# A change to a kernel

A Trainium2 kernel in raw Bass. Each change is traced through the code before it is run; then its result is given, and at the end why.

## The kernel

This version passes the check below. Parts that the changes do not touch are left out, as marked.

~~~python
# ... lines 1 to 4 stand in the diff
F32 = mybir.dt.float32
F32R = mybir.dt.float32r
ALU = mybir.AluOpType
ACT = mybir.ActivationFunctionType
AX = mybir.AxisListType
P = 128
D = 256
DK = D // P
EPS = 1e-5
BANK = 512
N_KEYS = 12544
TILES = N_KEYS // P
CHUNK_TILES = 4
CHUNK = CHUNK_TILES * P
TAIL_TILES = TILES % CHUNK_TILES
N_FULL = TILES // CHUNK_TILES
X0_HEADS = 16
X0_DK = 64
X0_DV = D // X0_HEADS
# ... lines 24 to 26 left out
A0_HEADS, A0_KV, A0_DH = 16, 4, 16
HID = 1024
# ... lines 29 to 34 stand in the diff
        self.sem, self.n = sem, 0
    def mark(self, inst):
        inst.then_inc(self.sem, 1)
        self.n += 1
        return (self.sem, self.n)
class Link:
    def __init__(self, sem, consumer, step=1):
        self.sem, self.consumer, self.step, self.n = sem, consumer, step, 0
    def sent_by(self, inst):
        inst.then_inc(self.sem, self.step)
    def wait(self):
        self.n += self.step
        self.consumer.wait_ge(self.sem, self.n)
# ... lines 48 to 51 left out
def build(nc, a, out):
    ctx = ExitStack()
    PE, AC, DV, GP, SP = nc.tensor, nc.scalar, nc.vector, nc.gpsimd, nc.sync
    def sb(name, shape, dt=F32, stack=ctx):
        return stack.enter_context(nc.sbuf_tensor(name, [P] + list(shape), dt))
    def sem(name):
        return ctx.enter_context(nc.semaphore(name))
    pe, ac, dv, gp = (Done(sem("s_" + n)) for n in ("pe", "act", "dve", "pool"))
    seen = {}
    def wait(eng, *points):
        for s, v in points:
            key = (id(eng), id(s))
            if seen.get(key, 0) < v:
                eng.wait_ge(s, v)
                seen[key] = v
    n_loads = [0]
    def load(dst, src, eng=SP):
        n_loads[0] += 1
        s = sem(f"s_load{n_loads[0]}")
        eng.dma_start(dst, src).then_inc(s, 16)
        return (s, 16)
    def settle(consumers):
        for eng, links in consumers.items():
# ... lines 75 to 79 left out
    ps = ctx.enter_context(nc.psum_tensor("ps", [P, 8, BANK], F32))
    ident = sb("ident", [P])
# ... lines 82 to 85 left out
    pos = sb("pos", [N_EXPERTS])
    pos99 = sb("pos99", [N_EXPERTS])
# ... lines 88 to 92 left out
    wait(GP, c0)
    GP.affine_select(out=ident[:, :], in_=ident[:, :], compare_op=ALU.not_equal, fill=1.0,
                     base=0, pattern=[[-1, P]], channel_multiplier=1)
    GP.affine_select(out=mask4[:, :], in_=mask4[:, :], compare_op=ALU.is_ge, fill=0.0,
                     base=0, pattern=[[-32, 4]], channel_multiplier=1)
    c1 = gp.mark(GP.affine_select(out=mask2[:, :], in_=mask2[:, :], compare_op=ALU.is_ge, fill=0.0,
                                  base=0, pattern=[[-64, 2]], channel_multiplier=1))
    wait(GP, c1)
    GP.affine_select(out=mask4[:, :], in_=mask4[:, :], compare_op=ALU.is_ge, fill=0.0,
                     base=31, pattern=[[32, 4]], channel_multiplier=-1)
    GP.affine_select(out=mask2[:, :], in_=mask2[:, :], compare_op=ALU.is_ge, fill=0.0,
                     base=63, pattern=[[64, 2]], channel_multiplier=-1)
# ... lines 105 to 110 left out
    xbuf = [sb("x_even", [D]), sb("x_odd", [D])]
    xn = sb("xn", [D])
    xnT = sb("xnT", [DK, P])
# ... lines 114 to 116 left out
    last = {"x": None, "xn_free": []}
# ... lines 118 to 124 stand in the diff
        readers[b] = []
        return b
# ... lines 127 to 130 left out
    def read_by(b, point, n=1):
        for i in range(n):
            readers[b + i].append(point)
    flip = [0]
    def copy_out(dst, src, banks, after, mul=None, eng=None):
        flip[0] += 1
        use_act = flip[0] % 2 if eng is None else eng == "act"
        if use_act:
            wait(AC, *after)
            i = AC.copy(dst, src) if mul is None else AC.mul(dst, src, mul)
            p = ac.mark(i)
        else:
            wait(DV, *after)
            i = (DV.tensor_copy(dst, src) if mul is None
                 else DV.tensor_scalar(dst, src, mul, None, ALU.mult))
            p = dv.mark(i)
        for b in banks:
            read_by(b, p)
        return p
    def matmuls(dst, pairs):
# ... lines 151 to 157 stand in the diff
        for i in range(0, len(blocks), per):
            part = blocks[i:i + per]
            b = next_bank()
            wait(PE, *after)
            for j, blk in enumerate(part):
                t = PE.transpose(ps[:, b, j * P:j * P + rows], blk, ident[0:rows, 0:rows])
# ... lines 164 to 171 stand in the diff
        s0 = dv.mark(DV.bn_stats(stat[:, 0:6], x[:, :]))
        wait(DV, s0)
        s1 = dv.mark(DV.bn_aggr(mv[:, :], stat[:, 0:6]))
        wait(DV, s1)
        s2 = dv.mark(DV.tensor_scalar(mv[:, 1:2], mv[:, 1:2], EPS, None, ALU.add))
        wait(GP, s2)
        s2 = gp.mark(GP.tensor_tensor(rstd[:, :], mv[:, 1:2], minus_half[:, :], ALU.pow))
        wait(DV, s2, *last["xn_free"])
        s3 = dv.mark(DV.tensor_scalar(xn[:, :], x[:, :], mv[:, 0:1], rstd[:, 0:1], ALU.subtract, ALU.mult))
        tp = transposed(lambda i, n: xnT[:, :, :], [xn[:, k * P:(k + 1) * P] for k in range(DK)], [s3])
        last["xn_free"] = tp
        return s3, tp
    def add_to_x(branch, after, banks=()):
        x, y = xbuf[state["x"]], xbuf[1 - state["x"]]
        wait(DV, *after)
        last["x"] = dv.mark(DV.tensor_tensor(y[:, :], x[:, :], branch, ALU.add))
        for b in banks:
            read_by(b, last["x"])
        state["x"] = 1 - state["x"]
# ... lines 191 to 196 stand in the diff
        SP.wait_ge(s, 16)
# ... lines 198 to 203 stand in the diff
        wk_hi, wk_lo = (sb(f"wk_{part}", [DK, X0_HEADS * X0_DK], F32R, st) for part in ("hi", "lo"))
# ... lines 205 to 210 left out
        ctx_free = Link(sem("s_ctx_free"), SP)
# ... lines 212 to 220 stand in the diff
        wk_in, wq_in = (a["L0_xattn_" + n].rearrange("(k p) n -> p k n", p=P) for n in ("wk", "wq"))
# ... lines 222 to 226 left out
        def split(hi, lo, w, cols, ld):
            wait(AC, ld)
            t = ac.mark(AC.copy(hi[:, :, cols], w[:, :, cols]))
            wait(DV, t, ld)
            return dv.mark(DV.tensor_tensor(lo[:, :, cols], w[:, :, cols], hi[:, :, cols], ALU.subtract))
        def queries(half, xnT_ok):
            b = next_bank()
            wait(PE, ld_wq[half], *xnT_ok)
# ... lines 235 to 239 left out
            scale, parts = float(X0_DK) ** -0.5, []
# ... lines 241 to 247 left out
            for rows, src, hs in parts:
                for dst in (top, low):
                    t = dv.mark(DV.scalar_tensor_tensor(out=q_lo[dst, hs, :], in0=src, scalar=scale,
# ... lines 251 to 262 stand in the diff
        dm = sb("dm", [X0_HEADS], stack=st)
# ... lines 264 to 269 stand in the diff
        init = gp.mark(GP.memset(vals[1][:, :, :, X0_DV:PADV], 1.0))
# ... lines 271 to 281 left out
        piece_from_dve = Link(sem("l_piece_from_dve"), PE)
# ... lines 283 to 285 left out
        out_kept = Link(sem("l_out_kept"), PE)
        alpha_ok = Link(sem("l_alpha_ok"), DV)
        self_dv = Link(sem("l_self_dv"), DV)
        S = lambda i: ps[:, 2 * i:2 * i + 2, :]
        T0, T1, K, O = (ps[:, b, :] for b in (4, 5, 6, 7))
        consumers = {
            PE: [to_turn, kept0, kept1, piece_from_act, piece_from_dve, k_kept, out_kept] + sem_ctx,
# ... lines 293 to 296 left out
        def k_products(slot, p, nt, K=K, free=False, wait_kept=True):
# ... lines 298 to 307 left out
        def k_high(p, nt, K=K):
# ... lines 309 to 312 left out
        def k_low(p, nt, K=K):
# ... lines 314 to 362 left out
        def exps(slot, p, nt):
            to_exp.wait()
            for j in range(2):
                i = AC.activation(probs[p % 2][:, j, 0:nt * P], S(p % 2)[:, j, 0:nt * P], ACT.Exp,
                                  bias=negm[slot][:, 2 * p + j:2 * p + j + 1], scale=1.0)
            to_turn.sent_by(i)
            if p == PAIRS - 1:
                alpha_ok.sent_by(AC.activation(alpha[:, :], dm[:, :], ACT.Exp))
# ... lines 371 to 398 left out
        def out_piece():
            for q in range(QUADS):
                m = PE.transpose(T0[:, q * P:(q + 1) * P], outT[:, q, :], ident[:, :])
            piece_to_dve.sent_by(m)
        def add_out():
            alpha_ok.wait()
            self_dv.sent_by(DV.tensor_tensor(acc[:, :, :], acc[:, :, :], bc(alpha[:, :], VW), ALU.mult))
            piece_to_dve.wait()
            self_dv.wait()
            piece_from_dve.sent_by(DV.tensor_tensor(
                acc[:, :, :], acc[:, :, :], T0.rearrange("p (h c) -> p h c", c=PADV)[:, :, 0:VW], ALU.add))
# ... lines 410 to 485 left out
        _, xnT_ok = layer_norm()
# ... lines 487 to 498 left out
        piece_from_dve.wait()
# ... lines 500 to 506 left out
        piece_from_dve.wait()
        v_piece(0, 1)
        keep_v(0, 1)
        for _ in key_banks[1:]:
            k_kept.wait()
        wait(PE, q_ok, init, *[r for b in range(8) for r in readers[b]])
# ... lines 513 to 516 left out
        load_chunk(0, 2)
# ... lines 518 to 523 stand in the diff
        with nc.Fori(0, n_loop) as i:
# ... lines 525 to 531 left out
        kept1.wait()
# ... lines 533 to 552 stand in the diff
    def softmax_heads(st, s_banks, n_heads, masked, after):
        banks = list(range(s_banks, s_banks + n_heads * P // BANK))
        per = BANK // P
# ... lines 556 to 635 stand in the diff
        wqT_f = wqT[:, :, :, :].rearrange("p k h c -> p k (h c)")
# ... lines 637 to 653 left out
        v_ok = copy_out(vp[:, :, 0:A0_DH], ps[:, bv, 0:KV].rearrange("p (g c) -> p g c", c=A0_DH), [bv],
                        [tv, zero], eng="act")
# ... lines 656 to 666 stand in the diff
            for j in range(G4):
# ... lines 668 to 672 left out
        b = next_bank()
# ... lines 674 to 713 stand in the diff
        h_ok = None
        for half in range(2):
# ... lines 716 to 722 left out
            for i in range(4):
                o = half * 4 + i
                wait(AC, ta)
                t = ac.mark(AC.activation(gate[:, o, :], ps[:, ba, i * P:(i + 1) * P], ACT.Silu,
                                          scale=scale[:, o:o + 1]))
                wait(DV, t, tb)
                h_ok = dv.mark(DV.scalar_tensor_tensor(
                    out=hT[0][:, o, :], in0=ps[:, bb, i * P:(i + 1) * P],
# ... lines 731 to 738 stand in the diff
                if o % 4 == 0:
# ... lines 740 to 742 left out
                if o % 4 == 3:
                    wait(AC, t)
                    for i in range(4):
                        q = o - 3 + i
                        s = (2 + n) * HB + q
# ... lines 748 to 754 stand in the diff
        y = sb("f_y", [D], stack=st)
        wait(DV, t, ld_s3)
# ... lines 757 to 789 stand in the diff
        w2_rows = a["L1_ffn_routed_w2"].rearrange("e (b p) n -> e p b n", p=P)
        sem_w = [Link(sem(f"s_expert{i}"), PE, 32) for i in range(E_UNROLL)]
# ... lines 792 to 798 stand in the diff
        scratch = sb("x1_scratch", [D], stack=st)
        const = sb("x1_const", [1], stack=st)
        wait(DV, enc_ok, ld_sim)
# ... lines 802 to 807 left out
        wait(DV, t, ld_bsim)
# ... lines 809 to 816 left out
        src = ps[:, b, 0:D].rearrange("p (k c) -> p k c", c=P)
# ... lines 818 to 828 left out
        acc = sb("x1_acc", [W], stack=st)
# ... lines 830 to 905 left out
        def step(n, last=N_FULL, free=False):
# ... lines 907 to 915 left out
        wait(PE, gT_ok, ones_in, init)
        wait(DV, init)
        wait(AC, init)
        for b in range(8):
            wait(PE, *readers[b])
# ... lines 921 to 939 left out
# ... lines 940 to 945 stand in the diff
# ... lines 946 to 952 left out
# ... lines 953 to 964 stand in the diff
# ... lines 965 to 968 left out
        t = ac.mark(AC.activation(small[:, 3:4], small[:, 1:2], ACT.Exp, bias=small[:, 2:3], scale=1.0))
# ... lines 970 to 975 stand in the diff
        t = matmuls(ps[:, b, D:W], [(weights[:, :], ones[:, 0:1])])
# ... lines 977 to 979 left out
# ... lines 980 to 985 stand in the diff
# ... lines 986 to 992 left out
# ... lines 993 to 1019 stand in the diff
        v = sb("a1_v", [HID], stack=st)
        q_ok, v_ok = [], []
        for half in range(2):
# ... lines 1023 to 1037 left out
        s0 = next_banks(4)
        after = []
        wait(PE, *q_ok)
        for o in range(HB):
# ... lines 1042 to 1057 stand in the diff
        for half in range(2):
# ... lines 1059 to 1069 left out
        b = next_bank()
# ... lines 1071 to 1101 stand in the diff
        n_t = [0]
# ... lines 1103 to 1160 stand in the diff
        r_dve = Link(sem("e_r_dve"), PE)
        y_full = Link(sem("e_y_full"), DV)
        y_kept = Link(sem("e_y_kept"), PE)
        w_free = Link(sem("e_w_free"), SP)
        consumers = {PE: [r_act, r_dve, y_kept] + sem_w, AC: [h_act], DV: [h_dve, y_full], SP: [w_free]}
        def up(n, w1, bias, free=False):
# ... lines 1167 to 1207 left out
            down(n, exp_w2[(n - 1) % E_UNROLL], comb[:, column(e)])
# ... lines 1209 to 1221 stand in the diff
        with nc.Fori(0, n_loop) as i:
# ... lines 1223 to 1226 left out
            settle(consumers)
# ... lines 1228 to 1237 stand in the diff
       "L0_ffn_h1_w", "L0_ffn_h1_s", "L0_ffn_h2_w", "L0_ffn_h2_s", "L0_ffn_w3_w", "L0_ffn_w3_s",
# ... lines 1239 to 1254 left out
~~~

## The check

Each version is built for the chip and then run in the instruction-level simulator with its race detector on. The run must end, and the outputs must be finite and agree with the reference within bounds. A version can fail by a data race, a semaphore race, a deadlock, NaN or inf, wrong values, a read of memory that it has not written, or a refusal by the build. The simulator fills memory that was never written with NaN and refuses most reads of bytes that still belong to an earlier tile.

## Change 1, to the kernel above

~~~diff
--- before.py
+++ after.py
@@ -1,4 +1,5 @@
 from contextlib import ExitStack
+from itertools import chain
 import concourse.bass as bass
 from concourse import mybir
 import numpy as np
@@ -29,6 +30,8 @@
 HB = HID // P
 A1_HEADS, A1_DH = 16, 64
 N_EXPERTS = 16
+SIDE = (4, 5, 5, 5, 6)
+SIDE1 = (4, 3, 3, 3, 3)
 E_UNROLL = 4
 class Done:
     def __init__(self, sem):
@@ -118,7 +121,10 @@
     state = {"x": 0}
     readers = {b: [] for b in range(8)}
     turn = [0]
+    busy = set()
     def next_bank():
+        while turn[0] % 8 in busy:
+            turn[0] += 1
         b = turn[0] % 8
         turn[0] += 1
         wait(PE, *readers[b])
@@ -151,7 +157,7 @@
         for i, (l, r) in enumerate(pairs):
             m = PE.matmul(dst, l, r, start=(i == 0), stop=(i == len(pairs) - 1))
         return pe.mark(m)
-    def transposed(dst, blocks, after):
+    def transposed(dst, blocks, after, eng=None):
         points = []
         per = BANK // P
         rows = blocks[0].shape[0]
@@ -164,8 +170,20 @@
             t = pe.mark(t)
             points.append(copy_out(dst(i, len(part)),
                                    ps[:, b, 0:len(part) * P].rearrange("p (n c) -> p n c", c=P)[:, :, 0:rows],
-                                   [b], [t]))
+                                   [b], [t], eng=eng))
         return points
+    def weight_T(ok, wT, w, n_out, n_in, ld, eng=None):
+        per = BANK // P
+        for k in range(n_in):
+            for i in range(0, n_out, per):
+                m = min(per, n_out - i)
+                ok += transposed(
+                    lambda _, n: wT[:, k, i * P:(i + n) * P].rearrange("p (n c) -> p n c", c=P),
+                    [w[:, o, k * P:(k + 1) * P] for o in range(i, i + m)], [ld], eng)
+                yield
+    def beside(work, n=10 ** 6):
+        for _ in zip(range(n), work):
+            pass
     def layer_norm():
         x = xbuf[state["x"]]
         wait(DV, last["x"])
@@ -191,6 +209,7 @@
     def bc(ap, n):
         return ap.unsqueeze(ap.ndim).to_broadcast(list(ap.shape) + [n])
     def finish():
+        layer0.close()
         wait(SP, last["x"])
         s = sem("s_out")
         SP.dma_start(out.rearrange("b s d -> (b s) d"), xbuf[state["x"]][:, :]).then_inc(s, 16)
@@ -198,6 +217,15 @@
         ctx.close()
     ld_x = load(xbuf[0][:, :], a["x"].rearrange("b s d -> (b s) d"))
     last["x"] = ld_x
+    KV = A0_KV * A0_DH
+    layer0 = ExitStack()
+    a0_wq = sb("a0_wq", [DK, D], stack=layer0)
+    a0_wk = sb("a0_wk", [D], stack=layer0)
+    a0_wv = sb("a0_wv", [D], stack=layer0)
+    a0_wo = sb("a0_wo", [DK, D], stack=layer0)
+    f_w1, f_w2 = sb("f_w1", [HB, D], stack=layer0), sb("f_w2", [HB, D], stack=layer0)
+    f_w3 = sb("f_w3", [DK, HID], stack=layer0)
+    f_h1 = sb("f_h1", [HB, HID], stack=layer0)
     ctx_rows = a["ctx_1024"].rearrange("b s d -> (b s) d")
     st = ExitStack()
     with st:
@@ -212,9 +240,14 @@
         def load_ctx(slot, rows, nt):
             sem_ctx[slot].sent_by(SP.dma_start(ctx_nat[slot][:, 0:nt, :],
                                               rows.rearrange("(p t) d -> p t d", t=nt)))
-        wq = sb("x0_wq", [DK, X0_HEADS * X0_DK], stack=st)
-        wk = sb("x0_wk", [DK, X0_HEADS * X0_DK], stack=st)
-        wv = sb("x0_wv", [DK, D], stack=st)
+        keys = sb("keys", [X0_HEADS, CHUNK], F32R, st)
+        raw = ExitStack()
+        wq = sb("x0_wq", [DK, X0_HEADS * X0_DK], stack=raw)
+        wk = sb("x0_wk", [DK, X0_HEADS * X0_DK], stack=raw)
+        wv = sb("x0_wv", [DK, D], stack=raw)
+        raw.close()
+        probs = [sb(f"probs{i}", [2, CHUNK], stack=st) for i in range(2)]
+        probsT = [sb(f"probsT{i}", [4, CHUNK], stack=st) for i in range(2)]
         tail_rows = TAIL_TILES * P
         full_chunks = ctx_rows[tail_rows:N_KEYS, :].rearrange("(c p t) d -> c p t d", p=P, t=CHUNK_TILES)
         halves = [slice(n * BANK, (n + 1) * BANK) for n in range(2)]
@@ -251,12 +284,9 @@
                                                         in1=q_hi[rows, hs, :], op0=ALU.mult, op1=ALU.subtract))
             read_by(b, t)
             return t
-        keys = sb("keys", [X0_HEADS, CHUNK], F32R, st)
         ctxT_hi = [sb(f"ctxT_hi{i}", [DK, CHUNK], F32R, st) for i in range(2)]
         ctxT_lo = [sb(f"ctxT_lo{i}", [DK, CHUNK], F32R, st) for i in range(2)]
         vals = [sb(f"vals{i}", [CHUNK_TILES, X0_HEADS, PADV], stack=st) for i in range(2)]
-        probs = [sb(f"probs{i}", [2, CHUNK], stack=st) for i in range(2)]
-        probsT = [sb(f"probsT{i}", [4, CHUNK], stack=st) for i in range(2)]
         outT = sb("outT", [QUADS, P], stack=st)
         negm = [sb(f"negm{i}", [X0_HEADS], stack=st) for i in range(2)]
         negc = sb("negc", [X0_HEADS], stack=st)
@@ -264,6 +294,8 @@
         alpha = sb("alpha", [X0_HEADS], stack=st)
         VW = X0_DV + 1
         acc = sb("acc", [X0_HEADS, VW], stack=st)
+        den = sb("x0_den", [X0_HEADS], stack=st)
+        y = sb("x0_y", [X0_HEADS, X0_DV], stack=st)
         GP.memset(negm[1][:, :], 3e38)
         GP.memset(acc[:, :, :], 0.0)
         GP.memset(vals[0][:, :, :, X0_DV:PADV], 1.0)
@@ -518,6 +550,13 @@
         load_chunk(1, 3)
         chunk(0, TAIL_TILES, 0, 2)
         load_chunk(0, 4)
+        ld_a0 = [load(a0_wq[:, :, :], a["L0_attn_Wq"].rearrange("(k p) n -> p k n", p=P)),
+                 load(a0_wk[0:KV, :], a["L0_attn_Wk"]),
+                 load(a0_wv[0:KV, :], a["L0_attn_Wv"]),
+                 load(a0_wo[:, :, :], a["L0_attn_Wo"].rearrange("(k p) n -> p k n", p=P))]
+        ld_w1, ld_w2, ld_w3, ld_h1 = [
+            load(w[:, :, :], a[n].rearrange("(b p) i -> p b i", p=P))
+            for w, n in ((f_w1, "L0_ffn_w1_w"), (f_w2, "L0_ffn_w2_w"), (f_w3, "L0_ffn_w3_w"), (f_h1, "L0_ffn_h1_w"))]
         chunk(1, CHUNK_TILES, TAIL_TILES, 2)
         settle(consumers)
         n_loop = (N_FULL - 4) // 2
@@ -533,20 +572,7 @@
         for half in range(2):
             weighted(N_FULL % 2, QUADS - 1, CHUNK_TILES, half)
         keep_out()
-        out_kept.wait()
-        out_piece()
-        add_out()
-        piece_from_dve.wait()
-        DV.wait_ge(piece_from_dve.sem, piece_from_dve.n)
-        DV.wait_ge(piece_from_dve.sem, piece_from_dve.n)
-        den = sb("x0_den", [X0_HEADS], stack=st)
-        y = sb("x0_y", [X0_HEADS, X0_DV], stack=st)
-        t = dv.mark(DV.reciprocal(den[:, :], acc[:, :, X0_DV]))
-        wait(DV, t)
-        t = dv.mark(DV.tensor_tensor(y[:, :, :], acc[:, :, 0:X0_DV], bc(den[:, :], X0_DV), ALU.mult))
-        add_to_x(y[:, :, :].rearrange("p h c -> p (h c)"), [t])
-        for b in range(8):
-            readers[b] = [last["x"]]
+        phase1_read = pe.mark(PE.transpose(K[:, 0:P], ident[:, :], ident[:, :]))
     def join():
         for e in (PE, AC, DV, GP, SP):
             wait(e, *[(d.sem, d.n) for d in (pe, ac, dv, gp) if d.n])
@@ -556,80 +582,116 @@
         name = "sm1" if masked else "sm0"
         e = sb(name + "_e", [n_heads, P], stack=st)
         mx, sm = sb(name + "_max", [n_heads], stack=st), sb(name + "_sum", [n_heads], stack=st)
-        for n, b in enumerate(banks):
+        def exps(n):
+            b = banks[n]
             hs = slice(n * per, (n + 1) * per)
             src = ps[:, b, :].rearrange("p (h c) -> p h c", c=P)
             wait(DV, after[n])
             if masked:
-                t = copy_out(e[:, hs, :], src, [b], [after[n]], eng="act")
-                wait(GP, t)
-                t = gp.mark(GP.affine_select(out=e[:, hs, :], in_=e[:, hs, :], compare_op=ALU.is_ge,
-                                             fill=-1e10, base=0, pattern=[[0, per], [-1, P]],
-                                             channel_multiplier=1))
-                wait(DV, t)
+                wait(DV, in_mask[n])
                 src = e[:, hs, :]
             t = dv.mark(DV.tensor_reduce(mx[:, hs], src, AX.X, ALU.max))
             wait(DV, t)
             t = dv.mark(DV.tensor_tensor(e[:, hs, :], src, bc(mx[:, hs], P), ALU.subtract))
             read_by(b, t)
             wait(AC, t)
-            t = ac.mark(AC.activation(e[:, hs, :], e[:, hs, :], ACT.Exp))
-            wait(DV, t)
+            return ac.mark(AC.activation(e[:, hs, :], e[:, hs, :], ACT.Exp))
+        in_mask = []
+        for n, b in enumerate(banks if masked else []):
+            hs = slice(n * per, (n + 1) * per)
+            t = copy_out(e[:, hs, :], ps[:, b, :].rearrange("p (h c) -> p h c", c=P), [b], [after[n]], eng="act")
+            wait(GP, t)
+            in_mask.append(gp.mark(GP.affine_select(
+                out=e[:, hs, :], in_=e[:, hs, :], compare_op=ALU.is_ge, fill=-1e10, base=0,
+                pattern=[[0, per], [-1, P]], channel_multiplier=1)))
+        points = [exps(0)]
+        for n in range(len(banks)):
+            if n + 1 < len(banks):
+                points.append(exps(n + 1))
+            hs = slice(n * per, (n + 1) * per)
+            wait(DV, points[n])
             t = dv.mark(DV.tensor_reduce(sm[:, hs], e[:, hs, :], AX.X, ALU.add))
             wait(DV, t)
             t = dv.mark(DV.reciprocal(sm[:, hs], sm[:, hs]))
             wait(DV, t)
             t = dv.mark(DV.tensor_tensor(e[:, hs, :], e[:, hs, :], bc(sm[:, hs], P), ALU.mult))
             yield e, t
-    join()
+    G4 = A0_HEADS // A0_KV
+    wo = sb("a0_wo_padded", [DK, A0_HEADS, 32], stack=layer0)
+    wqT = sb("a0_wqT", [DK, A0_HEADS, 32], stack=layer0)
+    wkT = sb("a0_wkT", [DK, A0_KV, G4, 32], stack=layer0)
+    wvT = sb("a0_wvT", [DK, KV], stack=layer0)
+    woT = sb("a0_woT", [A0_KV, D], stack=layer0)
+    vp = sb("a0_v", [A0_KV, 32], stack=layer0)
+    w1T, w2T = sb("f_w1T", [DK, HID], stack=layer0), sb("f_w2T", [DK, HID], stack=layer0)
+    w3T = sb("f_w3T", [HB, D], stack=layer0)
+    h1T = sb("f_h1T", [HB, HID], stack=layer0)
+    f_h2 = sb("f_h2", [HB, HID], stack=layer0)
+    hT = [sb(f"f_hT{i}", [HB, P], stack=layer0) for i in range(2)]
+    scale_rows = sb("f_scale_rows", [P], stack=layer0)
+    scale_names = ["L0_ffn_w1_s", "L0_ffn_w2_s", "L0_ffn_h1_s", "L0_ffn_h2_s"]
+    scale = sb("f_scale", [len(scale_names) * HB], stack=layer0)
+    s3 = sb("f_w3_s", [D], stack=layer0)
+    busy.update((4, 7))
+    for b in range(8):
+        readers[b] = []
+    wait(GP, phase1_read)
+    wait(AC, phase1_read)
+    for buf in (wo, wqT, wkT, vp):
+        flat = buf[(slice(None),) * (len(buf.shape))]
+        zero = gp.mark(GP.memset(flat, 0.0))
+    wait(AC, ld_a0[3], zero)
+    wo_ok = ac.mark(AC.copy(wo[:, :, :, 0:A0_DH], a0_wo[:, :, :].rearrange("p k (h c) -> p k h c", c=A0_DH)))
+    out_kept.wait()
+    out_piece()
+    add_out()
+    piece_from_dve.wait()
+    DV.wait_ge(piece_from_dve.sem, piece_from_dve.n)
+    t = dv.mark(DV.reciprocal(den[:, :], acc[:, :, X0_DV]))
+    wait(DV, t)
+    t = dv.mark(DV.tensor_tensor(y[:, :, :], acc[:, :, 0:X0_DV], bc(den[:, :], X0_DV), ALU.mult))
+    add_to_x(y[:, :, :].rearrange("p h c -> p (h c)"), [t])
+    wait(PE, *ld_a0)
+    b = next_bank()
+    for k in range(DK):
+        for o in range(DK):
+            t = PE.transpose(ps[:, b, (k * DK + o) * P:(k * DK + o + 1) * P],
+                             a0_wq[:, o, k * P:(k + 1) * P], ident[:, :])
+    t = pe.mark(t)
+    wqT_ok = copy_out(wqT[:, :, :, 0:A0_DH], ps[:, b, :].rearrange("p (k h c) -> p k h c", k=DK, c=A0_DH),
+                      [b], [t, zero], eng="act")
+    b = next_bank()
+    for n, w in enumerate((a0_wk, a0_wv)):
+        for k in range(DK):
+            c = (n * DK + k) * KV
+            t = PE.transpose(ps[:, b, c:c + KV], w[0:KV, k * P:(k + 1) * P], ident[0:KV, 0:KV])
+    t = pe.mark(t)
+    src = ps[:, b, 0:DK * KV].rearrange("p (k g c) -> p k g c", k=DK, c=A0_DH)
+    for j in range(G4):
+        wkT_ok = copy_out(wkT[:, :, :, j, 0:A0_DH], src, [b], [t, zero], eng="act")
+    wvT_ok = copy_out(wvT[:, :, :], ps[:, b, DK * KV:2 * DK * KV].rearrange("p (k c) -> p k c", k=DK),
+                      [b], [t], eng="act")
+    w1_ok, w2_ok, h1_ok, w3_ok, h2_ok = [], [], [], [], []
+    sem_h2 = sem("s_load_h2")
+    h2T = f_h1
+    ffn_weights = chain(
+        weight_T(w1_ok, w1T, f_w1, HB, DK, ld_w1, "act"), weight_T(w2_ok, w2T, f_w2, HB, DK, ld_w2, "act"),
+        weight_T(h1_ok, h1T, f_h1, HB, HB, ld_h1, "act"), weight_T(w3_ok, w3T, f_w3, DK, HB, ld_w3, "act"),
+        weight_T(h2_ok, h2T, f_h2, HB, HB, (sem_h2, 16), "act"))
+    wo_flat = wo[:, :, :, :].rearrange("p k h c -> p k (h c)")
+    beside(ffn_weights, 2)
+    _, xnT_ok = layer_norm()
+    busy.clear()
+    woT_ok = transposed(
+        lambda i, n: woT[:, i // DK:(i + n) // DK, :].rearrange("p g (k c) -> p (g k) c", c=P),
+        [wo_flat[:, k, g * P:(g + 1) * P] for g in range(A0_KV) for k in range(DK)], [wo_ok], "act")
+    wait(SP, last["x"])
+    SP.dma_start(f_h2[:, :, :], a["L0_ffn_h2_w"].rearrange("(b p) i -> p b i", p=P)).then_inc(sem_h2, 16)
+    ld_scales = [load(scale_rows[n * HB:(n + 1) * HB, :], a[name].rearrange("(b c) -> b c", c=P))
+                 for n, name in enumerate(scale_names)]
+    ld_s3 = load(s3[:, :], a["L0_ffn_w3_s"].partition_broadcast(P))
     st = ExitStack()
     with st:
-        G4 = A0_HEADS // A0_KV
-        wq = sb("a0_wq", [DK, D], stack=st)
-        wk_ = sb("a0_wk", [D], stack=st)
-        wv_ = sb("a0_wv", [D], stack=st)
-        wo = sb("a0_wo", [DK, A0_HEADS, 32], stack=st)
-        z = sb("a0_wo_raw", [DK, D], stack=st)
-        KV = A0_KV * A0_DH
-        ld = [load(wq[:, :, :], a["L0_attn_Wq"].rearrange("(k p) n -> p k n", p=P)),
-              load(wk_[0:KV, :], a["L0_attn_Wk"]),
-              load(wv_[0:KV, :], a["L0_attn_Wv"]),
-              load(z[:, :, :], a["L0_attn_Wo"].rearrange("(k p) n -> p k n", p=P))]
-        wqT = sb("a0_wqT", [DK, A0_HEADS, 32], stack=st)
-        wkT = sb("a0_wkT", [DK, A0_KV, G4, 32], stack=st)
-        wvT = sb("a0_wvT", [DK, KV], stack=st)
-        woT = sb("a0_woT", [A0_KV, D], stack=st)
-        vp = sb("a0_v", [A0_KV, 32], stack=st)
-        for buf in (wo, wqT, wkT, vp):
-            flat = buf[(slice(None),) * (len(buf.shape))]
-            zero = gp.mark(GP.memset(flat, 0.0))
-        wait(PE, *ld)
-        b = next_bank()
-        for k in range(DK):
-            for o in range(DK):
-                t = PE.transpose(ps[:, b, (k * DK + o) * P:(k * DK + o + 1) * P],
-                                 wq[:, o, k * P:(k + 1) * P], ident[:, :])
-        t = pe.mark(t)
-        wqT_ok = copy_out(wqT[:, :, :, 0:A0_DH], ps[:, b, :].rearrange("p (k h c) -> p k h c", k=DK, c=A0_DH),
-                          [b], [t, zero])
-        b = next_bank()
-        for n, w in enumerate((wk_, wv_)):
-            for k in range(DK):
-                c = (n * DK + k) * KV
-                t = PE.transpose(ps[:, b, c:c + KV], w[0:KV, k * P:(k + 1) * P], ident[0:KV, 0:KV])
-        t = pe.mark(t)
-        src = ps[:, b, 0:DK * KV].rearrange("p (k g c) -> p k g c", k=DK, c=A0_DH)
-        for j in range(G4):
-            wkT_ok = copy_out(wkT[:, :, :, j, 0:A0_DH], src, [b], [t, zero], eng="dve")
-        wvT_ok = copy_out(wvT[:, :, :], ps[:, b, DK * KV:2 * DK * KV].rearrange("p (k c) -> p k c", k=DK),
-                          [b], [t], eng="dve")
-        wait(DV, ld[3], zero)
-        t = dv.mark(DV.tensor_copy(wo[:, :, :, 0:A0_DH], z[:, :, :].rearrange("p k (h c) -> p k h c", c=A0_DH)))
-        wo_flat = wo[:, :, :, :].rearrange("p k h c -> p k (h c)")
-        woT_ok = transposed(
-            lambda i, n: woT[:, i // DK:(i + n) // DK, :].rearrange("p g (k c) -> p (g k) c", c=P),
-            [wo_flat[:, k, g * P:(g + 1) * P] for g in range(A0_KV) for k in range(DK)], [t])
-        _, xnT_ok = layer_norm()
         wait(PE, *xnT_ok, wqT_ok, wkT_ok, wvT_ok, *woT_ok)
         qT = sb("a0_qT", [A0_KV, P], stack=st)
         kbd = sb("a0_kbd", [A0_KV, G4, P], stack=st)
@@ -656,11 +718,14 @@
         s0 = next_banks(A0_KV)
         wait(PE, q_ok, kbd_ok, v_ok)
         after = [matmuls(ps[:, s0 + g, :], [(qT[:, g, :], kbd[:, g, :, :])]) for g in range(A0_KV)]
-        pT = sb("a0_pT", [A0_HEADS, P], stack=st)
+        pT = kbd[:, :, :, :].rearrange("p g j c -> p (g j) c")
         pT_ok = []
+        busy.update(range(s0, s0 + A0_KV))
         for g, (e, t) in enumerate(softmax_heads(st, s0, A0_HEADS, False, after)):
+            beside(ffn_weights, SIDE[g])
             pT_ok += transposed(lambda i, n: pT[:, g * G4:(g + 1) * G4, :],
                                 [e[:, g * G4 + j, :] for j in range(G4)], [t])
+        busy.clear()
         b = next_bank()
         for g in range(A0_KV):
             wait(PE, pT_ok[g])
@@ -674,40 +739,17 @@
         wait(PE, t)
         t = matmuls(ps[:, b, 0:D], [(oT[:, g, :], woT[:, g, :]) for g in range(A0_KV)])
         add_to_x(ps[:, b, 0:D], [t], [b])
-    join()
-    st = ExitStack()
+    st = layer0
     with st:
-        rows = sb("f_rows", [P], stack=st)
-        names = ["L0_ffn_w1_s", "L0_ffn_w2_s", "L0_ffn_h1_s", "L0_ffn_h2_s"]
-        ld_s = [load(rows[n * HB:(n + 1) * HB, :], a[s].rearrange("(b c) -> b c", c=P))
-                for n, s in enumerate(names)]
-        scale = sb("f_scale", [len(names) * HB], stack=st)
-        s3 = sb("f_w3_s", [D], stack=st)
-        ld_s3 = load(s3[:, :], a["L0_ffn_w3_s"].partition_broadcast(P))
-        w1, w2 = sb("f_w1", [HB, D], stack=st), sb("f_w2", [HB, D], stack=st)
-        h1, h2 = sb("f_h1", [HB, HID], stack=st), sb("f_h2", [HB, HID], stack=st)
-        w3 = sb("f_w3", [DK, HID], stack=st)
-        ld_w = [load(w[:, :, :], a[n].rearrange("(b p) i -> p b i", p=P))
-                for w, n in ((w1, "L0_ffn_w1_w"), (w2, "L0_ffn_w2_w"), (h1, "L0_ffn_h1_w"),
-                             (h2, "L0_ffn_h2_w"), (w3, "L0_ffn_w3_w"))]
         b = next_bank()
-        wait(PE, *ld_s)
-        ns = len(names) * HB
-        t = pe.mark(PE.transpose(ps[:, b, 0:ns], rows[0:ns, :], ident[0:ns, 0:ns]))
-        scale_ok = copy_out(scale[:, :], ps[:, b, 0:ns], [b], [t], eng="dve")
-        def weight_T(w, name, n_out, n_in, ld):
-            wT = sb(name, [n_in, n_out * P], stack=st)
-            ok = []
-            for k in range(n_in):
-                ok += transposed(
-                    lambda i, n: wT[:, k, i * P:(i + n) * P].rearrange("p (n c) -> p n c", c=P),
-                    [w[:, o, k * P:(k + 1) * P] for o in range(n_out)], [ld])
-            return wT, ok
-        w1T, w1_ok = weight_T(w1, "f_w1T", HB, DK, ld_w[0])
-        w2T, w2_ok = weight_T(w2, "f_w2T", HB, DK, ld_w[1])
+        wait(PE, *ld_scales)
+        ns = len(scale_names) * HB
+        t = pe.mark(PE.transpose(ps[:, b, 0:ns], scale_rows[0:ns, :], ident[0:ns, 0:ns]))
+        scale_ok = copy_out(scale[:, :], ps[:, b, 0:ns], [b], [t], eng="act")
+        beside(ffn_weights, SIDE[4])
         _, xnT_ok = layer_norm()
-        hT = [sb(f"f_hT{i}", [HB, P], stack=st) for i in range(2)]
-        gate = sb("f_gate", [HB, P], stack=st)
+        beside(ffn_weights)
+        gate = hT[1]
         wait(PE, *xnT_ok, *w1_ok, *w2_ok)
         wait(AC, scale_ok)
         wait(DV, scale_ok)
@@ -731,8 +773,7 @@
                     scalar=scale[:, HB + o:HB + o + 1], in1=gate[:, o, :], op0=ALU.mult, op1=ALU.mult))
             read_by(ba, t)
             read_by(bb, h_ok)
-        for n, w in enumerate((h1, h2)):
-            wT, w_ok = weight_T(w, f"f_h{n + 1}T", HB, HB, ld_w[2 + n])
+        for n, (wT, w_ok) in enumerate(((h1T, h1_ok), (h2T, h2_ok))):
             wait(PE, h_ok, *w_ok)
             src, dst = hT[n % 2], hT[1 - n % 2]
             for o in range(HB):
@@ -748,7 +789,6 @@
                         h_ok = ac.mark(AC.activation(dst[:, q, :], ps[:, b, i * P:(i + 1) * P], ACT.Gelu,
                                                      scale=scale[:, s:s + 1]))
                     read_by(b, h_ok)
-        w3T, w3_ok = weight_T(w3, "f_w3T", DK, HB, ld_w[4])
         b = next_bank()
         wait(PE, h_ok, *w3_ok)
         t = matmuls(ps[:, b, 0:D], [(hT[0][:, k, :], w3T[:, k, :]) for k in range(HB)])
@@ -757,33 +797,58 @@
         t = dv.mark(DV.tensor_tensor(y[:, :], ps[:, b, 0:D], s3[:, :], ALU.mult))
         read_by(b, t)
         add_to_x(y[:, :], [t])
-    join()
-    shared_w1 = sb("m_shared_w1", [DK, HID], stack=ctx)
-    shared_w2 = sb("m_shared_w2", [HB, D], stack=ctx)
-    exp_w1 = [sb(f"m_w1_{i}", [DK, HID], stack=ctx) for i in range(E_UNROLL)]
-    exp_w2 = [sb(f"m_w2_{i}", [HB, D], stack=ctx) for i in range(E_UNROLL)]
     RING = 6
     W = D + 1
+    ctx_one = [sb(f"ctx_one{i}", [CHUNK_TILES, W]) for i in range(RING)]
+    wsim = sb("x1_wsim", [3, D])
+    bsim = sb("x1_bsim", [1])
+    shared_w1 = sb("m_shared_w1", [DK, HID])
+    shared_w2 = sb("m_shared_w2", [HB, D])
+    exp_w1 = [sb(f"m_w1_{i}", [DK, HID]) for i in range(E_UNROLL)]
+    exp_w2 = [sb(f"m_w2_{i}", [HB, D]) for i in range(E_UNROLL)]
+    E = N_EXPERTS
+    rw = sb("m_router", [DK, E])
+    eb_ = sb("m_bias", [E])
+    b1 = sb("m_b1_rows", [P])
+    sb1 = sb("m_sb1_rows", [P])
+    b1T = sb("m_b1T", [E, HB])
+    sb1T = sb("m_sb1T", [HB])
+    b2 = sb("m_b2", [D])
+    sb2 = sb("m_sb2", [D])
+    a1_wT = [sb(f"a1_wT{n}", [DK, HID]) for n in range(3)]
+    a1_woT = sb("a1_woT", [HB, D])
+    a1_w = [exp_w2[2][:, :, :], exp_w2[3][:, :, :], exp_w1[3][:, :, :].rearrange("p k (b d) -> p (k b) d", d=D)]
+    a1_wo = exp_w1[2]
     st = ExitStack()
     with st:
-        wsim = sb("x1_wsim", [3, D], stack=st)
-        bsim = sb("x1_bsim", [1], stack=st)
-        ld_sim = load(wsim[:, :, :], a["L1_xattn_w_sim"].rearrange("(n d) -> n d", n=3).partition_broadcast(P))
-        ld_bsim = load(bsim[:, :], a["L1_xattn_b_sim"].partition_broadcast(P))
-        ctx_one = [sb(f"ctx_one{i}", [CHUNK_TILES, W], stack=st) for i in range(RING)]
+        wait(SP, *w3_ok)
         sem_ctx1 = [Link(sem(f"s1_ctx{i}"), PE, 16) for i in range(RING)]
         ctx1_free = Link(sem("s1_ctx_free"), SP)
-        for i in range(RING):
-            ones_in = gp.mark(GP.memset(ctx_one[i][:, :, D:W], 1.0))
         def load_ctx1(n, src, nt=CHUNK_TILES):
             sem_ctx1[n % RING].sent_by(SP.dma_start(ctx_one[n % RING][:, 0:nt, 0:D], src))
         load_ctx1(0, ctx_rows[0:TAIL_TILES * P, :].rearrange("(p t) d -> p t d", t=TAIL_TILES), TAIL_TILES)
-        for n in range(1, RING):
+        load_ctx1(1, full_chunks[0])
+        ld_sim = load(wsim[:, :, :], a["L1_xattn_w_sim"].rearrange("(n d) -> n d", n=3).partition_broadcast(P))
+        ld_bsim = load(bsim[:, :], a["L1_xattn_b_sim"].partition_broadcast(P))
+        for n in range(2, RING):
             load_ctx1(n, full_chunks[n - 1])
+        wait(GP, *w3_ok)
+        for i in range(RING):
+            ones_in = gp.mark(GP.memset(ctx_one[i][:, :, D:W], 1.0))
+        join()
         wqv = sb("x1_wqv", [4 * DK, D], stack=st)
         bqv = sb("x1_bqv", [D], stack=st)
         ld_qv = [load(wqv[:, :, :], a["L1_xattn_W_qv"].rearrange("(b p) n -> p b n", p=P)),
                  load(bqv[:, :], a["L1_xattn_b_qv"].partition_broadcast(P))]
+        ld_a1 = [load(w, a["L1_attn_" + n].rearrange("n h m -> (n h) m").rearrange("(b p) m -> p b m", p=P), AC)
+                 for w, n in zip(a1_w, "QKV")]
+        ld_a1.append(load(a1_wo[:, :, :], a["L1_attn_O"].rearrange("(k p) n -> p k n", p=P), AC))
+        ld_small = [load(rw[:, :, :], a["L1_ffn_router_w"].rearrange("(k p) n -> p k n", p=P), AC),
+                    load(eb_[:, :], a["L1_ffn_expert_bias"].partition_broadcast(P), AC),
+                    load(b1[:, :], a["L1_ffn_routed_b1"].rearrange("e (b c) -> (e b) c", c=P), AC),
+                    load(sb1[0:HB, :], a["L1_ffn_shared_b1"].rearrange("e (b c) -> (e b) c", c=P), AC),
+                    load(b2[0:E, :], a["L1_ffn_routed_b2"], AC),
+                    load(sb2[:, :], a["L1_ffn_shared_b2"].rearrange("e d -> (e d)").partition_broadcast(P), AC)]
         ld_shared = [load(shared_w1[:, :, :], a["L1_ffn_shared_w1"].rearrange("s (k p) n -> p (s k) n", p=P), AC),
                      load(shared_w2[:, :, :], a["L1_ffn_shared_w2"].rearrange("s (b p) n -> p (s b) n", p=P), AC)]
         w1_rows = a["L1_ffn_routed_w1"].rearrange("e (k p) n -> e p k n", p=P)
@@ -792,7 +857,7 @@
         def load_expert(slot, e, eng=SP):
             eng.dma_start(exp_w1[slot][:, :, :], w1_rows[e]).then_inc(sem_w[slot].sem, 16)
             eng.dma_start(exp_w2[slot][:, :, :], w2_rows[e]).then_inc(sem_w[slot].sem, 16)
-        for i in range(E_UNROLL):
+        for i in range(2):
             load_expert(i, i, AC)
         enc_ok, encT_ok = layer_norm()
         g = sb("x1_g", [D], stack=st)
@@ -940,6 +1005,15 @@
         t = dv.mark(DV.drain())
         for b in range(8):
             readers[b] = [t]
+        w_ok, woT_ok = [], []
+        def turn_o():
+            for i in range(0, HB, 2):
+                woT_ok.extend(transposed(
+                    lambda _, n: a1_woT[:, i:i + 2, :].rearrange("p b (k c) -> p (b k) c", c=P),
+                    [a1_wo[:, k, b * P:(b + 1) * P] for b in (i, i + 1) for k in range(DK)], [ld_a1[3]], "act"))
+                yield
+        attn_weights = chain(*[weight_T(w_ok, t, w, HB, DK, l, "act") for t, w, l in zip(a1_wT, a1_w, ld_a1)],
+                             turn_o())
         hat = sb("x1_hat", [D], stack=st)
         eh = sb("x1_eh", [D], stack=st)
         eb = sb("x1_eb", [D], stack=st)
@@ -953,12 +1027,14 @@
         eh_ok = dv.mark(DV.tensor_tensor(eh[:, :], xn[:, :], hat[:, :], ALU.mult))
         fin = N_FULL % RING
         t = dv.mark(DV.tensor_tensor(small[:, 1:2], const[:, :], negm[:, fin:fin + 1], ALU.subtract))
+        beside(attn_weights, SIDE1[0])
         b = next_bank()
         wait(PE, t)
         t = pe.mark(PE.transpose(ps[0:1, b, 0:P], small[:, 1:2], ident[:, :]))
         wait(DV, t)
         t = dv.mark(DV.tensor_reduce(row[0:1, 0:1], ps[0:1, b, 0:P], AX.X, ALU.max))
         read_by(b, t)
+        beside(attn_weights, SIDE1[1])
         b = next_bank()
         wait(PE, t)
         t = matmuls(ps[:, b, 0:1], [(ones[0:1, :], row[0:1, 0:1])])
@@ -970,6 +1046,7 @@
         wait(DV, t)
         weights = sb("x1_weights", [P], stack=st)
         t = dv.mark(DV.tensor_scalar(weights[:, :], ones[:, :], small[:, 3:4], None, ALU.mult))
+        beside(attn_weights, SIDE1[2])
         b = next_bank()
         wait(PE, t)
         matmuls(ps[:, b, 0:D], [(weights[:, :], xn[:, :])])
@@ -980,6 +1057,7 @@
         t = dv.mark(DV.scalar_tensor_tensor(out=eb[:, :], in0=ps[:, b, 0:D], scalar=small[:, 4:5],
                                             in1=xn[:, :], op0=ALU.mult, op1=ALU.mult))
         read_by(b, t)
+        beside(attn_weights, SIDE1[3])
         featT = sb("x1_featT", [3 * DK, P], stack=st)
         blocks = [f[:, k * P:(k + 1) * P] for f in (hat, eh, eb) for k in range(DK)]
         f_ok = transposed(lambda i, n: featT[:, i:i + n, :], blocks, [hat_ok, eh_ok, t])
@@ -993,27 +1071,16 @@
         t = dv.mark(DV.tensor_tensor(y[:, :], ps[:, b, 0:D], bqv[:, :], ALU.add))
         read_by(b, t)
         add_to_x(y[:, :], [t])
+    beside(attn_weights, SIDE1[4])
     join()
     st = ExitStack()
     with st:
-        wn = [sb(f"a1_w{n}", [HB, D], stack=st) for n in "qkv"]
-        ld = [load(w[:, :, :], a["L1_attn_" + n].rearrange("n h m -> (n h) m").rearrange("(b p) m -> p b m", p=P))
-              for w, n in zip(wn, "QKV")]
-        wo = sb("a1_wo", [DK, HID], stack=st)
-        ld_o = load(wo[:, :, :], a["L1_attn_O"].rearrange("(k p) n -> p k n", p=P))
-        wT, w_ok = [], []
-        for n, (w, l) in enumerate(zip(wn, ld)):
-            t = sb(f"a1_wT{n}", [DK, HID], stack=st)
-            wT.append(t)
-            for k in range(DK):
-                w_ok += transposed(
-                    lambda i, m: t[:, k, i * P:(i + m) * P].rearrange("p (n c) -> p n c", c=P),
-                    [w[:, o, k * P:(k + 1) * P] for o in range(HB)], [l])
-        woT = sb("a1_woT", [HB, D], stack=st)
-        woT_ok = transposed(
-            lambda i, n: woT[:, i // DK:(i + n) // DK, :].rearrange("p b (k c) -> p (b k) c", c=P),
-            [wo[:, k, b * P:(b + 1) * P] for b in range(HB) for k in range(DK)], [ld_o])
         _, xnT_ok = layer_norm()
+        beside(attn_weights)
+        wait(SP, *w_ok, *woT_ok)
+        for i in range(2, E_UNROLL):
+            load_expert(i, i)
+        wT, woT = a1_wT, a1_woT
         wait(PE, *xnT_ok, *w_ok)
         qT = sb("a1_qT", [HB, P], stack=st)
         kbd = sb("a1_kbd", [HB, 2, P], stack=st)
@@ -1042,16 +1109,17 @@
             t = matmuls(ps[:, s0 + o // 2, o % 2 * 2 * P:(o % 2 + 1) * 2 * P], [(qT[:, o, :], kbd[:, o, :, :])])
             if o % 2:
                 after.append(t)
-        for half in range(2):
-            b = next_bank()
-            t = matmuls(ps[:, b, :], [(xnT[:, k, :], wT[2][:, k, half * BANK:(half + 1) * BANK]) for k in range(DK)])
-            v_ok.append(copy_out(v[:, half * BANK:(half + 1) * BANK], ps[:, b, :], [b], [t], eng="act"))
-        last["xn_free"] = [t]
         pT = sb("a1_pT", [A1_HEADS, P], stack=st)
         pT_ok = []
         for n, (e, t) in enumerate(softmax_heads(st, s0, A1_HEADS, True, after)):
+            if n == 0:
+                for half in range(2):
+                    b = next_bank()
+                    t = matmuls(ps[:, b, :], [(xnT[:, k, :], wT[2][:, k, half * BANK:(half + 1) * BANK]) for k in range(DK)])
+                    v_ok.append(copy_out(v[:, half * BANK:(half + 1) * BANK], ps[:, b, :], [b], [t], eng="act"))
+                last["xn_free"] = [t]
             pT_ok += transposed(lambda i, m: pT[:, n * 4:(n + 1) * 4, :],
-                                [e[:, n * 4 + j, :] for j in range(4)], [t])
+                                [e[:, n * 4 + j, :] for j in range(4)], [t], "act")
         zT = sb("a1_zT", [HB, P], stack=st)
         z_ok = []
         wait(PE, *v_ok)
@@ -1071,31 +1139,22 @@
         wait(PE, *z_ok, *woT_ok)
         t = matmuls(ps[:, b, 0:D], [(zT[:, o, :], woT[:, o, :]) for o in range(HB)])
         add_to_x(ps[:, b, 0:D], [t], [b])
+    b = next_bank()
+    wait(PE, *ld_small)
+    PE.transpose(ps[:, b, 0:P], b1[:, :], ident[:, :])
+    t = pe.mark(PE.transpose(ps[:, b, P:P + HB], sb1[0:HB, :], ident[0:HB, 0:HB]))
+    b1_ok = copy_out(b1T[:, :, :], ps[:, b, 0:P].rearrange("p (e b) -> p e b", b=HB), [b], [t], eng="act")
+    sb1_ok = copy_out(sb1T[:, :], ps[:, b, P:P + HB], [b], [t], eng="act")
     join()
     st = ExitStack()
     with st:
-        E = N_EXPERTS
-        rw = sb("m_router", [DK, E], stack=st)
-        eb_ = sb("m_bias", [E], stack=st)
-        b1 = sb("m_b1_rows", [P], stack=st)
-        sb1 = sb("m_sb1_rows", [P], stack=st)
-        b2 = sb("m_b2", [D], stack=st)
-        sb2 = sb("m_sb2", [D], stack=st)
-        lds = [load(rw[:, :, :], a["L1_ffn_router_w"].rearrange("(k p) n -> p k n", p=P)),
-               load(eb_[:, :], a["L1_ffn_expert_bias"].partition_broadcast(P)),
-               load(b1[:, :], a["L1_ffn_routed_b1"].rearrange("e (b c) -> (e b) c", c=P)),
-               load(sb1[0:HB, :], a["L1_ffn_shared_b1"].rearrange("e (b c) -> (e b) c", c=P)),
-               load(b2[0:E, :], a["L1_ffn_routed_b2"]),
-               load(sb2[:, :], a["L1_ffn_shared_b2"].rearrange("e d -> (e d)").partition_broadcast(P))]
-        b1T = sb("m_b1T", [E, HB], stack=st)
-        sb1T = sb("m_sb1T", [HB], stack=st)
-        b = next_bank()
-        wait(PE, *lds)
-        PE.transpose(ps[:, b, 0:P], b1[:, :], ident[:, :])
-        t = pe.mark(PE.transpose(ps[:, b, P:P + HB], sb1[0:HB, :], ident[0:HB, 0:HB]))
-        b1_ok = copy_out(b1T[:, :, :], ps[:, b, 0:P].rearrange("p (e b) -> p e b", b=HB), [b], [t], eng="dve")
-        sb1_ok = copy_out(sb1T[:, :], ps[:, b, P:P + HB], [b], [t], eng="dve")
         _, xnT_ok = layer_norm()
+        acc = sb("m_acc", [D], stack=st)
+        acc1 = sb("m_acc1", [D], stack=st)
+        accs = [acc, acc1]
+        wait(GP, last["x"], *ld_small)
+        acc_ok = gp.mark(GP.tensor_tensor(acc[:, :], xbuf[state["x"]][:, :], sb2[:, :], ALU.add))
+        busy.update(range(6))
         b = next_bank()
         wait(PE, *xnT_ok)
         t = matmuls(ps[:, b, 0:E], [(xnT[:, k, :], rw[:, k, :]) for k in range(DK)])
@@ -1103,58 +1162,44 @@
         def tmp(n):
             n_t[0] += 1
             return sb(f"m_t{n_t[0]}", [n], stack=st)
-        def chain(inst):
+        def then(inst):
             p = dv.mark(inst)
             wait(DV, p)
             return p
         lg = tmp(E)
-        wait(DV, t, *lds)
-        t = chain(DV.tensor_tensor(lg[:, :], ps[:, b, 0:E], eb_[:, :], ALU.add))
+        wait(DV, t, *ld_small)
+        t = then(DV.tensor_tensor(lg[:, :], ps[:, b, 0:E], eb_[:, :], ALU.add))
         read_by(b, t)
         tops, hots = [], []
         for n in range(2):
             m, eq, cand, first_, hot = tmp(1), tmp(E), tmp(E), tmp(1), tmp(E)
-            chain(DV.tensor_reduce(m[:, :], lg[:, :], AX.X, ALU.max))
-            chain(DV.tensor_scalar(eq[:, :], lg[:, :], m[:, 0:1], None, ALU.is_equal))
-            chain(DV.scalar_tensor_tensor(out=cand[:, :], in0=eq[:, :], scalar=-99.0, in1=pos99[:, :],
+            then(DV.tensor_reduce(m[:, :], lg[:, :], AX.X, ALU.max))
+            then(DV.tensor_scalar(eq[:, :], lg[:, :], m[:, 0:1], None, ALU.is_equal))
+            then(DV.scalar_tensor_tensor(out=cand[:, :], in0=eq[:, :], scalar=-99.0, in1=pos99[:, :],
                                           op0=ALU.mult, op1=ALU.add))
-            chain(DV.tensor_reduce(first_[:, :], cand[:, :], AX.X, ALU.min))
-            chain(DV.tensor_scalar(hot[:, :], pos[:, :], first_[:, 0:1], None, ALU.is_equal))
+            then(DV.tensor_reduce(first_[:, :], cand[:, :], AX.X, ALU.min))
+            then(DV.tensor_scalar(hot[:, :], pos[:, :], first_[:, 0:1], None, ALU.is_equal))
             tops.append(m)
             hots.append(hot)
             if n == 0:
                 rest = tmp(E)
-                chain(DV.scalar_tensor_tensor(out=rest[:, :], in0=hot[:, :], scalar=-3e38, in1=lg[:, :],
+                then(DV.scalar_tensor_tensor(out=rest[:, :], in0=hot[:, :], scalar=-3e38, in1=lg[:, :],
                                               op0=ALU.mult, op1=ALU.add))
                 lg = rest
         d, e2, s, r, w2_ = tmp(1), tmp(1), tmp(1), tmp(1), tmp(1)
         comb, comb1 = tmp(E), tmp(E)
-        t = chain(DV.tensor_tensor(d[:, :], tops[1][:, :], tops[0][:, :], ALU.subtract))
+        t = then(DV.tensor_tensor(d[:, :], tops[1][:, :], tops[0][:, :], ALU.subtract))
         wait(AC, t)
         t = ac.mark(AC.activation(e2[:, :], d[:, :], ACT.Exp))
         wait(DV, t)
-        chain(DV.tensor_scalar(s[:, :], e2[:, :], 1.0, None, ALU.add))
-        chain(DV.reciprocal(r[:, :], s[:, :]))
-        chain(DV.tensor_tensor(w2_[:, :], e2[:, :], r[:, :], ALU.mult))
-        chain(DV.tensor_scalar(comb1[:, :], hots[0][:, :], r[:, 0:1], None, ALU.mult))
-        t = chain(DV.scalar_tensor_tensor(out=comb[:, :], in0=hots[1][:, :], scalar=w2_[:, 0:1], in1=comb1[:, :],
+        then(DV.tensor_scalar(s[:, :], e2[:, :], 1.0, None, ALU.add))
+        then(DV.reciprocal(r[:, :], s[:, :]))
+        then(DV.tensor_tensor(w2_[:, :], e2[:, :], r[:, :], ALU.mult))
+        then(DV.tensor_scalar(comb1[:, :], hots[0][:, :], r[:, 0:1], None, ALU.mult))
+        t = then(DV.scalar_tensor_tensor(out=comb[:, :], in0=hots[1][:, :], scalar=w2_[:, 0:1], in1=comb1[:, :],
                                           op0=ALU.mult, op1=ALU.add))
-        b = next_bank()
-        wait(PE, t)
-        t = pe.mark(PE.transpose(ps[0:E, b, 0:P], comb[:, :], ident[:, :]))
-        combT = sb("m_combT", [P], stack=st)
-        t = copy_out(combT[0:E, :], ps[0:E, b, 0:P], [b], [t], eng="dve")
-        b = next_bank()
-        wait(PE, t)
-        t = matmuls(ps[:, b, 0:D], [(combT[0:E, :], b2[0:E, :])])
-        acc = sb("m_acc", [D], stack=st)
-        wait(DV, t)
-        acc_ok = dv.mark(DV.tensor_tensor(acc[:, :], ps[:, b, 0:D], sb2[:, :], ALU.add))
-        read_by(b, acc_ok)
+        comb_ok = t
         hid = [sb(f"m_hid{i}", [HB, P], stack=st) for i in range(2)]
-        acc1 = sb("m_acc1", [D], stack=st)
-        accs = [acc, acc1]
-        acc1_ok = gp.mark(GP.memset(acc1[:, :], 0.0))
         h_act = Link(sem("e_h_act"), AC)
         h_dve = Link(sem("e_h_dve"), DV)
         r_act = Link(sem("e_r_act"), PE)
@@ -1209,13 +1254,23 @@
         column = lambda e: slice(e, e + 1) if isinstance(e, int) else bass.ds(e, 1)
         b1T_flat = b1T[:, :, :].rearrange("p e b -> p (e b)")
         bias_rows = lambda e, o: b1T_flat[:, column(e * HB + o)]
-        wait(PE, *ld_shared, *[r for b in range(8) for r in readers[b]])
-        wait(DV, acc_ok, acc1_ok, b1_ok, sb1_ok)
+        wait(PE, *ld_shared, *[r for b in range(6) for r in readers[b]])
+        wait(DV, b1_ok, sb1_ok)
         wait(AC, b1_ok, sb1_ok)
         up(0, shared_w1, lambda o: sb1T[:, o:o + 1])
         sem_w[0].wait()
         up(1, exp_w1[0], lambda o: bias_rows(0, o))
+        b = next_bank()
+        wait(PE, comb_ok)
+        t = pe.mark(PE.transpose(ps[0:E, b, 0:P], comb[:, :], ident[:, :]))
+        combT = sb("m_combT", [P], stack=st)
+        t = copy_out(combT[0:E, :], ps[0:E, b, 0:P], [b], [t], eng="dve")
+        wait(DV, acc_ok)
         down(0, shared_w2, None)
+        b = next_bank()
+        wait(PE, t)
+        t = matmuls(ps[:, b, 0:D], [(combT[0:E, :], b2[0:E, :])])
+        wait(DV, copy_out(acc1[:, :], ps[:, b, 0:D], [b], [t], eng="dve"))
         step(1, 0, False)
         settle(consumers)
         n_loop = (E - E_UNROLL) // E_UNROLL
@@ -1228,10 +1283,9 @@
         for e in range(1 + n_loop * E_UNROLL, E - 1):
             step(e + 1, e, False)
         down(E, exp_w2[(E - 1) % E_UNROLL], comb[:, E - 1:E])
-        y = sb("m_y", [D], stack=st)
         DV.drain()
-        t = dv.mark(DV.tensor_tensor(y[:, :], acc[:, :], acc1[:, :], ALU.add))
-        add_to_x(y[:, :], [t])
+        last["x"] = dv.mark(DV.tensor_tensor(xbuf[1 - state["x"]][:, :], acc[:, :], acc1[:, :], ALU.add))
+        state["x"] = 1 - state["x"]
     return finish()
 INS = ["x", "ctx_1024", "L0_xattn_wq", "L0_xattn_wk", "L0_xattn_wv", "L0_attn_Wq", "L0_attn_Wk",
        "L0_attn_Wv", "L0_attn_Wo", "L0_ffn_w1_w", "L0_ffn_w1_s", "L0_ffn_w2_w", "L0_ffn_w2_s",
~~~

### Trace

1. The diff in order.
   - Imports `chain`; adds `SIDE`, `SIDE1`, `busy`, `weight_T`, `beside`, and an `eng` argument to `transposed`.
   - `finish` closes `layer0`. New `layer0` buffers `a0_wq` to `f_h1` are allocated ahead of the x0 stack.
   - `wq/wk/wv` of x0 move into `raw`, closed at once, so `probs/probsT` overlay them. `den` and `y` move up.
   - Layer-0 weights are loaded on SP before the x0 loop.
   - The tail of x0 (`out_piece`, `add_out`) moves after the stack closes; `phase1_read` replaces a join.
   - `softmax_heads` is pipelined by one bank, with the masks up front.
   - a0: `pT` aliases `kbd`, and weight transposes run beside the softmax with `busy` banks.
   - FFN: `gate = hT[1]`, `h2T = f_h1`, weights from the generators.
   - x1: buffers move to `ctx`, SP waits `w3_ok`, a1 and MoE weights load early, transposes run beside.
   - a1: the v matmuls move into the softmax loop.
   - MoE: `chain` becomes `then`, `acc` is seeded with x, the bias product goes to `acc1`, and `busy` holds banks 0 to 5.

2. `weight_T` and `beside`: does the late lambda see a wrong `k` or `i`? `transposed` calls `dst(i, len(part))` before the `yield`, so the values are current. With `m` = 4 or 2 there is one trip. The steps are w1 4, w2 4, h1 16, w3 8 and h2 16, 48 in all. The draws are 2, then 4+5+5+5, then 6, then the rest. `zip(range(n), work)` asks the range first, so no step is lost.

3. Overlay of `layer0` on the closed x0 stack. `GP.memset` on `wo`, `wqT`, `wkT` and `vp` follows `wait(GP, phase1_read)`, and AC waits the same point. `phase1_read` is a PE transpose issued after every score and weighted matmul, and the Trainium skill's TensorE page states that matmuls complete in program order. `acc`, `den` and `y` are still read afterwards. The second `layer0` group takes 4+4+4+0.5+4+0.5+8+8+8+32+32+8+0.5+0.125+1, about 114.6 KiB. Before `acc` the x0 stack prints 16 (`wk_hi/lo`), 32 (`keys`), 24 (`probs`, `probsT`), 16 (`ctxT`), `vals` and `outT`, plus omitted buffers. Their exact total cannot be formed, so no fault follows from the printed lines.

4. Is `wv` of x0 still read once `probsT` covers it? The reading lines are left out, while `split` takes a general `w` into `hi`/`lo`. Nothing printed shows a late read.

5. Banks after x0. `readers` are emptied while `busy` holds 4 and 7. `T0` (bank 4) is read by `add_out`, and PE passes `piece_from_dve.wait()` afterwards. Bank 7 is covered by `out_kept.wait()`. After `busy.clear()` both are safe.

6. a0: `pT` over `kbd`. The copy into `pT` waits on transposes issued on PE after all four score matmuls, so every read of `kbd` is finished. In this loop `t` is not reassigned between the `for` and `transposed(..., [t])`; `beside` has its own scope. Closed.

7. FFN: `h2T = f_h1` is written by AC after h2 transposes, which follow every h1 transpose on PE. `f_h2` is loaded after `wait(SP, last["x"])` and read after `(sem_h2, 16)`. `gate = hT[1]` is overwritten by the h1 Gelu only after a PE matmul that waited on `h_ok`, the last DVE read of `gate`. Closed.

8. x1 loads before `join()`. Six `ctx_one` tiles take 6 × 4112 = 24672 bytes and `wsim` 3072, 27748 with `bsim`. They lie over `a0_wq` through `f_w3`, 30 KiB. `wait(SP, *w3_ok)` follows the last transpose of `f_w3`, and w1 and w2 come earlier in the chain. Closed by that wait.

9. a1 softmax loop, with `t` followed by hand:
   `for n, (e, t) in enumerate(softmax_heads(st, s0, A1_HEADS, True, after)):`
   At n = 0 the generator yields `t`, the DVE mark of `tensor_tensor(e[:, hs, :], e[:, hs, :], bc(sm...), ALU.mult)` for heads 0 to 3. Then comes
   `if n == 0: for half in range(2): ... t = matmuls(ps[:, b, :], ...)`
   which rebinds `t` to a PE mark. Next comes
   `pT_ok += transposed(..., [e[:, n * 4 + j, :] for j in range(4)], [t], "act")`.
   Inside, `wait(PE, *after)` waits on PE's own semaphore for the v matmul. The DVE mark of the multiply is no longer named anywhere.

10. Does another wait cover it? The multiply is the newest DVE mark at that point: `exps(1)` was emitted before it, and the generator has not resumed. A covering wait must name that count or a later one on DVE. The only other PE waits before the transposes are `next_bank()`'s `wait(PE, *readers[b])`. The v copies use `eng="act"`, and readers of those banks were recorded earlier, none of them being the multiply, which reads SBUF only. So PE may read `e[:, 0:4, :]` while DVE is still doing the reduce, reciprocal and multiply. The overview page of the Trainium skill says engines synchronise only through semaphores.

11. Trips n = 1 to 3: `t` comes fresh from the generator and is not rebound, so those are ordered. Bank reuse at n = 2 comes round to `s0`, whose mask copies were all emitted up front and are in `readers`. Only trip 0 is bare.

12. MoE: `comb_ok` is waited on by PE before its transpose. `acc` is written by GP and awaited by DVE before `down(0, ...)`. `acc1` is fully written by the copy before `step(1, 0, False)`. With `busy` 0 to 5, `next_bank` gives 6 and 7. No earlier fault is seen there.

13. Weighing: everything before a1 closes on printed waits or rests on omitted lines. The rebinding of `t` at n = 0 removes the only PE wait on the DVE normalisation of heads 0 to 3, on every schedule. The value may also come out wrong, since unnormalised exponentials could be transposed, but the race detector meets the unordered write and read of `sm1_e` first. The forecast is a data race between VectorE and TensorE on that buffer.

Verdict before the run: it fails with a data race (chance of passing: 3 in 100).

### Result

The version failed with a data race.

~~~text
RaceCondition: Single-core race (core 0)
READ(sm1_e) without proper synchronization with prior op WRITE(sm1_e) which is DVE instruction #1327, but this READ is only synchronized with DVE instructions through #1320.
Prior Instruction I-5235 : DVE TensorTensor wait:S[s_dve]>=102 out=[dt.float32@sm1_e_set:[[2048, 128], [1, 512]]] in=[dt.float32@sm1_e_set:[[2048, 128], [1, 512]], dt.float32@sm1_sum_set:[[16, 128], [1, 4], [0, 128]]] op=AluOpType.mult  update:S[s_dve]++1
Current Instruction I-5245 :  PE Matmult wait:S[s_pe]>=169 out=[dt.float32@ps_set+1024:[[4096, 128], [1, 128]]] in=[dt.float32@ident_set:[[128, 128], [1, 128]], dt.float32@sm1_e_set:[[2048, 128], [1, 128]]] start_tensor_calc=True stop_tensor_calc=True is_transpose=True tile_size=(128, 128) tile_position=(0, 0) 
~~~

## Trying a fix

Step 9 found this fault. The unsynchronised write of sm1_e, DVE #1327 (I-5235), is the normalising multiply of trip 0; the PE transpose I-5245 waits only s_pe>=169, the rebound t. A repair can keep the generator's DVE mark; a separate name for the v matmul's mark keeps the move.

~~~diff
--- before.py
+++ after.py
@@ -1116,7 +1116,7 @@
                 for half in range(2):
                     b = next_bank()
-                    t = matmuls(ps[:, b, :], [(xnT[:, k, :], wT[2][:, k, half * BANK:(half + 1) * BANK]) for k in range(DK)])
-                    v_ok.append(copy_out(v[:, half * BANK:(half + 1) * BANK], ps[:, b, :], [b], [t], eng="act"))
-                last["xn_free"] = [t]
+                    tv = matmuls(ps[:, b, :], [(xnT[:, k, :], wT[2][:, k, half * BANK:(half + 1) * BANK]) for k in range(DK)])
+                    v_ok.append(copy_out(v[:, half * BANK:(half + 1) * BANK], ps[:, b, :], [b], [tv], eng="act"))
+                last["xn_free"] = [tv]
             pT_ok += transposed(lambda i, m: pT[:, n * 4:(n + 1) * 4, :],
                                 [e[:, n * 4 + j, :] for j in range(4)], [t], "act")
~~~

With `tv` for the v matmuls, `t` still names the DVE multiply when `transposed` waits, so PE reads heads 0 to 3 after it; trips 1 to 3 were already ordered. No instruction, buffer or bank is added. The run had already passed x0, a0, the FFN and x1 when it stopped, if the detector goes in execution order. The risk left is a hidden fault in the MoE part, with its moved loads, bias product and reserved banks. Chance of passing: 77 in 100.

The patched version passed the check.

The run confirms that naming the v matmul's mark `tv` removes the race and that no second fault stops the check; the patched version was not run on a chip. The patch cures the fault: `t` again carries the multiply's mark into `transposed`. It adds no wait beyond that dependency and keeps the v matmuls inside the softmax loop, so no part of the change is given up.

## Why change 1 failed

The deciding rule, from the code and the message, is that PE needs a wait on the mark of the DVE write it reads, or on a mark that is ordered after it.

Before the change the v loop stood ahead of the softmax loop. Each trip then bound `t` afresh, so PE waited for the multiply.

A chip would be exposed too: the Trainium skill's big-picture page says engines run in parallel and synchronise only through semaphores. PE could transpose heads 0 to 3 before or during their normalisation. In trip 0 no printed wait orders that read after their subtraction or their exponential either, so it could meet values from before those too. How often that would happen was not measured.

The trace in hindsight. Steps 9 and 10 decided it, and both hold against the message, with one limit: the "must name" of step 10 is too narrow, since the mark of another engine that had waited for the multiply would cover it too, and no such mark is printed at that point. Recounts hold: 48 transpose steps, about 114.6 KiB, 27748 bytes against 30 KiB, and at n = 2 the reuse of `s0`, given the message's bank 2 at n = 0. Steps 3 and 4 left the x0 space total and the late read of `wv` on omitted lines; steps 5 and 12 also lean partly on such lines. The patched version keeps all those lines, so its pass settles these doubts for the simulator only. No second fault was named, and none showed.

To carry over. When a block that assigns a reused name such as `t` is moved inside a loop that binds the same name as its completion point, check which engine's mark reaches the later wait on each trip, above all on the trips that run the moved block.
